# Layer-1 attention: scratch halves for the row-maximum pass, per-use reciprocal buffers, and extra semaphore waits around the shift pipeline

A Trainium2 kernel in raw Bass, reviewed for correctness before it was run.

## The reference

~~~python
import numpy as np
import jax
import jax.numpy as jnp
def _softmax(x, axis=-1):
    return jax.nn.softmax(x, axis=axis)
def _gelu(x):
    return jax.nn.gelu(x, approximate=True)
def _silu(x):
    return jax.nn.silu(x)
def _sigmoid(x):
    return jax.nn.sigmoid(x)
def _layernorm(x, axis=-1, eps=1e-05):
    m = jnp.mean(x, axis=axis, keepdims=True)
    v = jnp.var(x, axis=axis, keepdims=True)
    return (x - m) / jnp.sqrt(v + eps)
def _scatter_add(tgt, idx, src, axis=0):
    return tgt.at[idx].add(src)
def _segment_sum(src, seg, n):
    return jax.ops.segment_sum(src, seg, n)
kernel_name = 'mk_prb_d2_jaxref_r8_964d70'
def setup_inputs(seed: int=0):
    np.random.seed(seed)
    _w = jnp.asarray
    def _L0_attn_setup():
        import jax, jax.numpy as jnp
        import numpy as np
        DIM = 128
        key = jax.random.key(seed)
        kx, kw = jax.random.split(key)
        x = jax.random.normal(kx, (4, 256, DIM), dtype=jnp.float32)
        W_qkv = jax.random.normal(kw, (3 * DIM, DIM), dtype=jnp.float32) * DIM ** (-0.5)
        return {'x': x, 'W_qkv': W_qkv}
    _L0_attn_in = _L0_attn_setup()
    def _L0_ffn_setup():
        import jax, jax.numpy as jnp
        import numpy as np
        from jax import lax
        B, S, D = (4, 256, 128)
        E = 8
        K = 2
        F = 408
        NORM_TOPK = True
        key = jax.random.key(seed)
        ks = jax.random.split(key, 8)
        sd = 0.02
        return {'x': jax.random.normal(ks[0], (B, S, D), jnp.float32), 'gate_w': jax.random.normal(ks[1], (E, D), jnp.float32) * sd, 'gate_b': jnp.zeros((E,), jnp.float32), 'up_w': jax.random.normal(ks[2], (E, F, D), jnp.float32) * sd, 'up_b': jnp.zeros((E, F), jnp.float32), 'gp_w': jax.random.normal(ks[3], (E, F, D), jnp.float32) * sd, 'gp_b': jnp.zeros((E, F), jnp.float32), 'down_w': jax.random.normal(ks[4], (E, D, F), jnp.float32) * sd, 'down_b': jnp.zeros((E, D), jnp.float32)}
    _L0_ffn_in = _L0_ffn_setup()
    def _L1_attn_setup():
        import jax, jax.numpy as jnp
        import numpy as np
        import math
        N_HEAD = 16
        LATENT_RANK = 64
        key = jax.random.key(seed)
        ks = jax.random.split(key, 8)
        B, T, C, H, R = (4, 256, 128, N_HEAD, LATENT_RANK)
        std = 0.02
        return {'hidden_states': jax.random.normal(ks[0], (B, T, C), jnp.float32), 'basis_w': jax.random.normal(ks[1], (R, C), jnp.float32) * std, 'core': jax.random.normal(ks[2], (R, R), jnp.float32) * std, 'head_residual': jax.random.normal(ks[3], (H, R, R), jnp.float32) * (std / 10.0), 'v_w': jax.random.normal(ks[4], (C, C), jnp.float32) * std, 'v_b': jnp.zeros((C,), jnp.float32), 'o_w': jax.random.normal(ks[5], (C, C), jnp.float32) * std, 'o_b': jnp.zeros((C,), jnp.float32)}
    _L1_attn_in = _L1_attn_setup()
    def _L1_ffn_setup():
        import jax, jax.numpy as jnp
        import numpy as np
        E = 8
        TOPK = 2
        def _moe_forward(x, Wg, W1, W2, W3):
            B, S, D = x.shape
            xt = x.reshape(-1, D)
            T = xt.shape[0]
            logits = xt @ Wg.T
            scores = jax.nn.softmax(logits, axis=-1)
            w, idx = jax.lax.top_k(scores, TOPK)
            w = w / (w.sum(axis=-1, keepdims=True) + 1e-20)
            cw = jnp.zeros((T, E), xt.dtype).at[jnp.arange(T)[:, None], idx].add(w)
            h = jax.nn.silu(jnp.einsum('td,ehd->teh', xt, W1)) * jnp.einsum('td,ehd->teh', xt, W3)
            out = jnp.einsum('teh,edh->ted', h, W2)
            y = jnp.einsum('te,ted->td', cw, out)
            return y.reshape(B, S, D)
        key = jax.random.key(seed)
        k0, k1, k2, k3, k4 = jax.random.split(key, 5)
        B, S, D, H = (1, 256, 128, 352)
        scale = 0.02
        x = jax.random.normal(k0, (B, S, D), jnp.float32)
        Wg = jax.random.normal(k1, (E, D), jnp.float32) * scale
        W1 = jax.random.normal(k2, (E, H, D), jnp.float32) * scale
        W2 = jax.random.normal(k3, (E, D, H), jnp.float32) * scale
        W3 = jax.random.normal(k4, (E, H, D), jnp.float32) * scale
        return {'x': x, 'Wg': Wg, 'W1': W1, 'W2': W2, 'W3': W3}
    _L1_ffn_in = _L1_ffn_setup()
    _d = {'L0_attn_x': _L0_attn_in['x'], 'L0_attn_W_qkv': _L0_attn_in['W_qkv'], 'L0_ffn_gate_w': _L0_ffn_in['gate_w'], 'L0_ffn_gate_b': _L0_ffn_in['gate_b'], 'L0_ffn_up_w': _L0_ffn_in['up_w'], 'L0_ffn_up_b': _L0_ffn_in['up_b'], 'L0_ffn_gp_w': _L0_ffn_in['gp_w'], 'L0_ffn_gp_b': _L0_ffn_in['gp_b'], 'L0_ffn_down_w': _L0_ffn_in['down_w'], 'L0_ffn_down_b': _L0_ffn_in['down_b'], 'L1_attn_basis_w': _L1_attn_in['basis_w'], 'L1_attn_core': _L1_attn_in['core'], 'L1_attn_head_residual': _L1_attn_in['head_residual'], 'L1_attn_v_w': _L1_attn_in['v_w'], 'L1_attn_v_b': _L1_attn_in['v_b'], 'L1_attn_o_w': _L1_attn_in['o_w'], 'L1_attn_o_b': _L1_attn_in['o_b'], 'L1_ffn_Wg': _L1_ffn_in['Wg'], 'L1_ffn_W1': _L1_ffn_in['W1'], 'L1_ffn_W2': _L1_ffn_in['W2'], 'L1_ffn_W3': _L1_ffn_in['W3']}
    _x0 = _d['L0_attn_x']
    _d['L0_attn_x'] = jax.random.normal(jax.random.fold_in(jax.random.key(seed), 1), (4, 1024, 128), dtype=_x0.dtype)
    del _x0
    return _d
def reference(L0_attn_x, L0_attn_W_qkv, L0_ffn_gate_w, L0_ffn_gate_b, L0_ffn_up_w, L0_ffn_up_b, L0_ffn_gp_w, L0_ffn_gp_b, L0_ffn_down_w, L0_ffn_down_b, L1_attn_basis_w, L1_attn_core, L1_attn_head_residual, L1_attn_v_w, L1_attn_v_b, L1_attn_o_w, L1_attn_o_b, L1_ffn_Wg, L1_ffn_W1, L1_ffn_W2, L1_ffn_W3):
    def _L0_attn_ref(x, W_qkv):
        import jax, jax.numpy as jnp
        import numpy as np
        DIM = 128
        qkv = jnp.einsum('bnd,ed->bne', x, W_qkv)
        B, N, _ = qkv.shape
        qkv = qkv.reshape(B, N, 3, DIM).transpose(2, 0, 1, 3)
        q, k, v = (qkv[0], qkv[1], qkv[2])
        scale = DIM ** (-0.5)
        attn = jnp.einsum('bnd,bmd->bnm', q * scale, k)
        attn = jax.nn.softmax(attn, axis=-1)
        out = jnp.einsum('bnm,bmd->bnd', attn, v)
        return out
    def _L0_ffn_ref(x, gate_w, gate_b, up_w, up_b, gp_w, gp_b, down_w, down_b):
        import jax, jax.numpy as jnp
        import numpy as np
        from jax import lax
        B, S, D = (4, 256, 128)
        E = 8
        K = 2
        F = 408
        NORM_TOPK = True
        bs, slen, dim = x.shape
        xf = x.reshape(-1, dim)
        N = xf.shape[0]
        scores = jax.nn.softmax(xf @ gate_w.T + gate_b, axis=-1)
        top_w, top_idx = lax.top_k(scores, K)
        if NORM_TOPK:
            top_w = top_w / (top_w.sum(-1, keepdims=True) + 1e-20)
        comb = jnp.zeros((N, E), xf.dtype).at[jnp.arange(N)[:, None], top_idx].add(top_w)
        def step(acc, p):
            uw, ub, gw, gb, dw, db, w = p
            h = jax.nn.silu((xf @ gw.T + gb) * (xf @ uw.T + ub))
            return (acc + w[:, None] * (h @ dw.T + db), None)
        y0 = jnp.zeros_like(xf)
        y, _ = lax.scan(step, y0, (up_w, up_b, gp_w, gp_b, down_w, down_b, comb.T))
        return y.reshape(bs, slen, dim)
    def _L1_attn_ref(hidden_states, basis_w, core, head_residual, v_w, v_b, o_w, o_b):
        import jax, jax.numpy as jnp
        import numpy as np
        import math
        N_HEAD = 16
        LATENT_RANK = 64
        B, T, C = hidden_states.shape
        H = N_HEAD
        R = LATENT_RANK
        head_dim = C // H
        latent = jnp.einsum('btc,rc->btr', hidden_states, basis_w)
        core_sym = 0.5 * (core + core.T)
        centered = head_residual - head_residual.mean(axis=0, keepdims=True)
        head_mats = core_sym[None] / float(H) + centered
        lt = jnp.einsum('btr,hrs->bhts', latent, head_mats)
        att = jnp.einsum('bhts,bus->bhtu', lt, latent) * (1.0 / math.sqrt(R))
        causal = jnp.tril(jnp.ones((T, T), jnp.bool_))
        att = jnp.where(causal[None, None], att, jnp.float32(-jnp.inf))
        att = jax.nn.softmax(att, axis=-1)
        v = (hidden_states @ v_w.T + v_b).reshape(B, T, H, head_dim).transpose(0, 2, 1, 3)
        y = att @ v
        y = y.transpose(0, 2, 1, 3).reshape(B, T, C)
        y = y @ o_w.T + o_b
        return y
    def _L1_ffn_ref(x, Wg, W1, W2, W3):
        import jax, jax.numpy as jnp
        import numpy as np
        E = 8
        TOPK = 2
        def _moe_forward(x, Wg, W1, W2, W3):
            B, S, D = x.shape
            xt = x.reshape(-1, D)
            T = xt.shape[0]
            logits = xt @ Wg.T
            scores = jax.nn.softmax(logits, axis=-1)
            w, idx = jax.lax.top_k(scores, TOPK)
            w = w / (w.sum(axis=-1, keepdims=True) + 1e-20)
            cw = jnp.zeros((T, E), xt.dtype).at[jnp.arange(T)[:, None], idx].add(w)
            h = jax.nn.silu(jnp.einsum('td,ehd->teh', xt, W1)) * jnp.einsum('td,ehd->teh', xt, W3)
            out = jnp.einsum('teh,edh->ted', h, W2)
            y = jnp.einsum('te,ted->td', cw, out)
            return y.reshape(B, S, D)
        return _moe_forward(x, Wg, W1, W2, W3)
    x = L0_attn_x
    xn = _layernorm(x, axis=-1)
    x = x + _L0_attn_ref(xn, L0_attn_W_qkv) + _L0_ffn_ref(xn, L0_ffn_gate_w, L0_ffn_gate_b, L0_ffn_up_w, L0_ffn_up_b, L0_ffn_gp_w, L0_ffn_gp_b, L0_ffn_down_w, L0_ffn_down_b)
    xn = _layernorm(x, axis=-1)
    x = x + _L1_attn_ref(xn, L1_attn_basis_w, L1_attn_core, L1_attn_head_residual, L1_attn_v_w, L1_attn_v_b, L1_attn_o_w, L1_attn_o_b) + _L1_ffn_ref(xn, L1_ffn_Wg, L1_ffn_W1, L1_ffn_W2, L1_ffn_W3)
    return x
_drawn_inputs = setup_inputs
def setup_inputs(seed=0):
    import zlib
    import numpy as np
    out = dict(_drawn_inputs(seed))
    spreads = {'L0_ffn_gate_b': (0.0, 0.1),
     'L0_ffn_up_b': (0.0, 0.8),
     'L0_ffn_gp_b': (0.0, 0.8),
     'L0_ffn_down_b': (0.0, 0.1),
     'L1_attn_v_b': (0.0, 2.0),
     'L1_attn_o_b': (0.0, 0.534)}
    factors = {'L0_ffn_up_w': 7.19,
     'L0_ffn_gp_w': 7.234,
     'L0_ffn_down_w': 6.58,
     'L1_attn_basis_w': 64.0,
     'L1_attn_core': 64.0,
     'L1_attn_head_residual': 64.0,
     'L1_attn_v_w': 28.994,
     'L1_ffn_Wg': 8.0,
     'L1_ffn_W1': 8.0,
     'L1_ffn_W2': 8.0,
     'L1_ffn_W3': 8.0}
    for name, (base, spread) in spreads.items():
        noise = np.random.default_rng([zlib.crc32(name.encode()), seed]).standard_normal(out[name].shape)
        drawn = base * np.exp(spread * noise) if base else spread * noise
        out[name] = jnp.asarray(drawn.astype(out[name].dtype))
    for name, factor in factors.items():
        out[name] = (out[name] * factor).astype(out[name].dtype)
    return out
~~~

## The kernel before

This version failed with a data race:

~~~text
RaceCondition: Single-core race (core 0)
WRITE(gat) without proper synchronization with prior op WRITE(gat) which is DVE instruction #941, but this WRITE is only synchronized with DVE instructions through #936.
Prior Instruction I-7666 : DVE TENSOR_TENSOR_REDUCE_ADD_MAX wait:S[aux_full]>=9 out=[dt.bfloat16@gat_set:[[1024, 128], [1, 128]], dt.float32@maxima1_set:[[96, 128], [1, 1]]] in=[dt.float32@PS_set+3072:[[4096, 128], [1, 128]], dt.bfloat16@late_set+384:[[512, 128], [1, 128]], -300000000000000000000000000000000000000, 1] isa_opcode=174 verify=True op_name=TENSOR_TENSOR_REDUCE_ADD_MAX rd1_en=True subdim=0 shape=CustomDveShape.TTSS imm2=0.0 row=1 perf_max=0 stateful=False 
Current Instruction I-7668 : DVE TENSOR_TENSOR_REDUCE_ADD_MAX wait:S[aux_full]>=10 out=[dt.bfloat16@gat_set:[[1024, 128], [1, 256]], dt.float32@maxima1_set+1:[[96, 128], [1, 1]]] in=[dt.float32@PS_set+3584:[[4096, 128], [1, 256]], dt.bfloat16@late_set+256:[[512, 128], [1, 256]], -300000000000000000000000000000000000000, 1] isa_opcode=174 verify=True op_name=TENSOR_TENSOR_REDUCE_ADD_MAX rd1_en=True subdim=0 shape=CustomDveShape.TTSS imm2=0.0 row=1 perf_max=0 stateful=False 
~~~

Parts that the change does not touch are left out, as marked.

~~~python
from contextlib import ExitStack
import numpy as np
import concourse.bass as bass
from concourse import mybir
F32 = mybir.dt.float32
F16 = mybir.dt.float16
BF16 = mybir.dt.bfloat16
I32 = mybir.dt.int32
U32 = mybir.dt.uint32
ALU = mybir.AluOpType
ACT = mybir.ActivationFunctionType
AX = mybir.AxisListType
P = 128
D = 128
BATCH, SEQ = 4, 1024
NT = BATCH * SEQ // P
TB = SEQ // P
NE = 8
F0, F1 = 408, 352
CH0 = [102] * 4
CH1 = [128, 128, 96]
NTILE = 72
NSLOT = NTILE * P
HEADS, RANK, HD = 16, 64, 8
HG = 4
NG = BATCH * HEADS // HG
EPS = 1e-5
BIG = 1e30
SHIFT = 16.0
def known_below(i, bound):
    return isinstance(i, int) and i < bound
def turn_of(j):
    return j // 2 if isinstance(j, int) else j >> 1
def sequence_of(n):
    return n // TB if isinstance(n, int) else (n >> (TB.bit_length() - 1)).with_bounds(min_val=0, max_val=BATCH - 1)
def tile_loop(eng, count, body, peel=2, tail=2):
    for i in range(peel):
        body(i, i % 2)
    with eng.Fori(peel // 2, (count - tail) // 2) as pair:
        body(2 * pair, 0)
        body(2 * pair + 1, 1)
    for i in range(count - tail, count):
        body(i, i % 2)
def two_layers(nc, a, out):
    with ExitStack() as ctx:
        def sb(name, shape, dt=F32):
            return ctx.enter_context(nc.sbuf_tensor(name, shape, dt))
        def dram(name, shape, dt=F32):
            return nc.dram_tensor(name, shape, dt).ap()
        def sem(name):
            return ctx.enter_context(nc.semaphore(name))
        PS = ctx.enter_context(nc.psum_tensor("PS", [P, 8, 512], F32))
        slots_in = [dram("slots_in0", [NSLOT, D]), dram("slots_in1", [NSLOT, D])]
        slots_out = [dram("slots_out0", [NSLOT, D]), dram("slots_out1", [NSLOT, D])]
        X = sb("X", [P, NT, D])
        XN = sb("XN", [P, NT, D])
# ... lines 57 to 77 left out
        ye = sb("ye", [P, 2, D])
        gat = sb("gat", [P, 4, D])
        ARENA = 30400
        arena = sb("arena", [P, ARENA])
# ... lines 82 to 94 left out
        RT = [carve(NT * NE).rearrange("p (n e) -> p n e", e=NE) for _ in range(6)]
# ... lines 96 to 108 left out
        lat = carve(BATCH * SEQ)
        lat_hi = carve(BATCH * SEQ // 2, F16)
        lat_lo = carve(BATCH * SEQ // 2, F16)
        v9 = carve(NT * HEADS * (HD + 1)).rearrange("p (n h c) -> p n h c", h=HEADS, c=HD + 1)
        lt_hl = carve(2 * HG * SEQ // 2, F16).rearrange("p (k h t) -> p k h t", k=2, h=HG)
        lt_hm = carve(2 * HG * SEQ // 2, F16).rearrange("p (k h t) -> p k h t", k=2, h=HG)
        prob1 = [carve(HG * w).rearrange("p (h t) -> p h t", h=HG) for w in (SEQ, SEQ - P)]
        V_COLS = TB * HG * (HD + 1)
# ... lines 117 to 120 left out
        wq = sb("wq", [P, 3 * D + NE])
        gb = sb("gb", [P, NE])
        heads_fixed = sb("heads_fixed", [P, 2, HG * RANK])
        q_fixed = heads_fixed[:, 0, :].rearrange("p (k t) -> p k t", k=2)
        nmax = sb("nmax", [P, 2])
        den = sb("den", [P, 2])
        rden = sb("rden", [P, 2])
        wv1 = sb("wv1", [P, D + NE])
        basis = sb("basis", [P, P])
        vb = sb("vb", [P, D])
        ob = sb("ob", [P, D])
        ow = sb("ow", [P, D])
        lg1 = sb("lg1", [P, NT, NE])
        heads = sb("heads", [P, HEADS, RANK])
        late = sb("late", [P, 512], BF16)
        late16 = sb("late16", [P, P], BF16)
        ident16 = sb("ident16", [P, P], BF16)
        identh = sb("identh", [P, P], F16)
        junk = gat[:].rearrange("p a b -> p (a b)").bitcast(BF16)
        maxima1 = sb("maxima1", [P, 2, HG, 12])
        shift = sb("shift", [P, 2, 2, HG, TB], F16)
        shiftT = sb("shiftT", [2 * HG * TB, 2, P], F16)
        rden1 = sb("rden1", [P, 4, HG])
        y_fixed = xn_fixed
        yT = xnT
        o_tmp = ye
        block_sems = {}
        def S(name):
            if name not in block_sems:
                block_sems[name] = sem(name)
            return block_sems[name]
        loaded_x = S("loaded_x")
        loaded_w0 = S("loaded_w0")
        loaded_w1 = S("loaded_w1")
        W1_LOADS = 11
        loaded_moe = [S("loaded_moe0"), S("loaded_moe1")]
        zeroed = S("zeroed")
        names = ("stats mv var sd rstd xs_ready xn_ready xn_t xt_ready proj ev_act ev_dve route route_act "
                 "route_pe routed scattered xe_t xeT_ready up_done pre_ready hid_ready hid_t "
                 "hidT_ready dn_done ye_ready gat_used half_sum both_ready").split()
        L = [{n: S(n + str(l)) for n in names} for l in range(2)]
# ... lines 162 to 186 left out
        def route_pool(pool, l):
# ... lines 188 to 197 left out
            for n in range(NT):
                if n >= 2:
                    pool.wait_ge(s["gat_used"], n - 1)
                for c in range(2):
                    pool.indirect_dma_start(
                        out=gat[:, 2 * (n % 2) + c, :], out_offset=None, in_=slots_out[l],
                        in_offset=bass.IndirectOffsetOnAxis(ap=slot[l][c][:, n:n + 1], axis=0),
                    ).then_inc(s["gathered"][n % 2], 16)
        def proj_pe(pe, l):
# ... lines 207 to 212 left out
            def project(n, k):
                pe.wait_ge(s["xt_ready"], n + 1)
                if not known_below(n, 2):
                    pe.wait_ge(s["ev_act"], n - 1)
                    pe.wait_ge(s["ev_dve"], n - 1)
                bank = PS[:, 2 + k, :]
                if l == 0:
                    pe.matmul(bank[:, 0:P], wq[:, D:2 * D], xnT[:, k, :], start=True, stop=True)
                    pe.matmul(bank[:, P:2 * P], wq[:, 0:D], xnT[:, k, :], start=True, stop=True)
                else:
                    pe.matmul(bank[:, 0:P], basis[:], xnT[:, k, :], start=True, stop=True)
                rows = wq[:, 2 * D:3 * D + NE] if l == 0 else wv1[:]
                pe.matmul(PS[:, 4 + k, 0:D + NE], xnT[:, k, :], rows,
# ... lines 226 to 436 left out
        def norm_dve(dve, l):
            s = L[l]
            for n in range(NT):
                ins = dve.bn_stats(stats[:, n, :], X[:, n, :])
            ins.then_inc(s["stats"], 1)
            dve.wait_ge(s["stats"], 1)
            for n in range(NT):
                ins = dve.bn_aggr(mean_var[:, n, :], stats[:, n, :])
            ins.then_inc(s["mv"], 1)
            dve.wait_ge(s["mv"], 1)
            dve.tensor_scalar(std[:], mean_var[:, :, 1], EPS, None, ALU.add).then_inc(s["var"], 1)
            dve.wait_ge(s["sd"], 1)
            dve.reciprocal(rstd[:], std[:]).then_inc(s["rstd"], 1)
            dve.wait_ge(s["rstd"], 1)
        def proj_dve(dve, l):
            s = L[l]
            def normalise(n, k):
                if not known_below(n, 2):
                    dve.wait_ge(s["xn_t"], n - 1)
                for dst, done in ((xn_fixed[:, k, :], "xs_ready"), (XN[:, bass.ds(n, 1), :], "xn_ready")):
                    dve.tensor_scalar(dst, X[:, bass.ds(n, 1), :], mean_var[:, bass.ds(n, 1), 0],
                                      rstd[:, bass.ds(n, 1)], ALU.subtract, ALU.mult).then_inc(s[done], 1)
            def copy_v(n, k):
                dve.wait_ge(s["proj"], n + 1)
                if l == 1:
                    dve.tensor_tensor(v9[:, bass.ds(n, 1), :, 0:HD],
                                      PS[:, 4 + k, 0:D].rearrange("p (o h c) -> p o h c", o=1, h=HEADS),
                                      vb[:].rearrange("p (o h c) -> p o h c", o=1, h=HEADS), ALU.add)
                    dve.tensor_copy(lg1[:, bass.ds(n, 1), :], PS[:, 4 + k, D:D + NE].unsqueeze(1))
                    dve.wait_ge(s["ev_act"], n + 1)
                    dve.tensor_tensor(lat_lo[0:RANK, bass.ds(n * P, P)], PS[0:RANK, 2 + k, 0:P],
# ... lines 468 to 477 left out
        def route_dve(dve, l):
            s = L[l]
            count = [0]
            def link(ins):
                count[0] += 1
                ins.then_inc(s["route"], 1)
                dve.wait_ge(s["route"], count[0])
            def wide(t):
                return t[:].unsqueeze(2).to_broadcast([P, NT, NE])
            def over_tiles(t):
                return t[:].unsqueeze(1).to_broadcast([P, NT, NE])
            rel, ex, tmp, hot1, chosen, hot2 = RT
            top, first, second, e2, z, tot = r_small
# ... lines 491 to 500 left out
            link(dve.tensor_scalar(tmp[:], rel[:], 0.0, None, ALU.is_ge))
            link(dve.tensor_tensor(tmp[:], tmp[:], over_tiles(iota_e), ALU.mult))
            link(dve.tensor_reduce(first[:], tmp[:], AX.X, ALU.min))
            link(dve.tensor_tensor(hot1[:], over_tiles(iota_e), wide(first), ALU.is_equal))
            link(dve.scalar_tensor_tensor(out=ex[:].rearrange("p n e -> p (n e)"),
                                          in0=hot1[:].rearrange("p n e -> p (n e)"), scalar=-BIG,
                                          in1=rel[:].rearrange("p n e -> p (n e)"), op0=ALU.mult, op1=ALU.add))
            dve.tensor_reduce(second[:], ex[:], AX.X, ALU.max).then_inc(s["route_act"], 1)
            dve.wait_ge(s["route_act"], 4)
            link(dve.tensor_tensor(tmp[:], ex[:], wide(second), ALU.is_equal))
            link(dve.tensor_tensor(tmp[:], tmp[:], over_tiles(iota_e), ALU.mult))
            link(dve.tensor_reduce(first[:], tmp[:], AX.X, ALU.min))
            link(dve.tensor_tensor(hot2[:], over_tiles(iota_e), wide(first), ALU.is_equal))
            dve.tensor_tensor(chosen[:], hot1[:], hot2[:], ALU.add).then_inc(s["route_pe"], 1)
            link(dve.reciprocal(z[:], z[:]))
            link(dve.tensor_tensor(e2[:], e2[:], z[:], ALU.mult))
            link(dve.scalar_tensor_tensor(out=tot[:], in0=z[:], scalar=1e-20, in1=e2[:], op0=ALU.add, op1=ALU.add))
            link(dve.reciprocal(tot[:], tot[:]))
            link(dve.tensor_tensor(w_top[l][0][:], z[:], tot[:], ALU.mult))
            link(dve.tensor_tensor(w_top[l][1][:], e2[:], tot[:], ALU.mult))
            dve.wait_ge(s["route_pe"], 2)
            link(dve.tensor_copy(rel[:].rearrange("p n e -> p (n e)"), PS[:, 5, 0:NT * NE]))
# ... lines 523 to 532 left out
            link(dve.tensor_tensor(rel[:].rearrange("p n e -> p (n e)").rearrange("p (e n) -> p e n", e=NE),
                                   total[:].unsqueeze(2).to_broadcast([P, NE, NT]),
                                   steps128[:].unsqueeze(1).to_broadcast([P, NE, NT]), ALU.is_gt))
            link(dve.tensor_reduce(n_tiles[:], rel[:].rearrange("p n e -> p (n e)").rearrange("p (e n) -> p e n", e=NE),
                                   AX.X, ALU.add))
# ... lines 538 to 543 left out
            link(dve.tensor_tensor(nxt[:], ends[:], n_tiles[:], ALU.subtract))
            link(dve.tensor_scalar(nxt[:], nxt[:], float(P), None, ALU.mult))
            link(dve.tensor_tensor(src[:], src[:], over_tiles(nxt), ALU.add))
            link(dve.tensor_tensor(r_map[:], tile_no[:].unsqueeze(2).to_broadcast([P, NTILE, NE]),
                                   ends[:].unsqueeze(1).to_broadcast([P, NTILE, NE]), ALU.is_ge))
            link(dve.tensor_reduce(r_tile[:], r_map[:], AX.X, ALU.add))
            link(dve.tensor_scalar(expert_of[l][:], r_tile[:], float(NE - 1), None, ALU.min))
            for c, hot in enumerate((hot1, hot2)):
                link(dve.tensor_tensor(rel[:], hot[:], src[:], ALU.mult))
                link(dve.tensor_reduce(tot[:], rel[:], AX.X, ALU.add))
                ins = dve.tensor_copy(slot[l][c][:], tot[:])
                if c == 0:
                    link(ins)
            ins.then_inc(s["routed"], 1)
        def attention0_dve(dve):
            def maxima(n, k):
# ... lines 560 to 569 left out
            def add(n, k):
                dve.wait_ge(exp_done, n + 1)
                dve.reciprocal(rden[:, k:k + 1], den[:, k:k + 1]).then_inc(rden_done, 1)
                dve.wait_ge(rden_done, n + 1)
                dve.wait_ge(pv_done, n + 1)
                dve.scalar_tensor_tensor(out=X[:, bass.ds(n, 1), :], in0=PS[:, 6 + k, 0:D].unsqueeze(1), scalar=rden[:, k:k + 1],
                                         in1=X[:, bass.ds(n, 1), :], op0=ALU.mult, op1=ALU.add).then_inc(x_att0, 1)
            def step(n, k):
                if not (isinstance(n, int) and n == NT - 1):
# ... lines 579 to 585 left out
        def moe_dve(dve, l):
            s = L[l]
            FW = F0 if l == 0 else F1
            dve.wait_ge(loaded_moe[l], 16 * 4)
            def biased_product(j, k):
                if l == 1:
# ... lines 592 to 594 left out
                    dve.tensor_tensor(hid[:, k, 0:FW], pre[:, k, 0:FW], PS[:, 2 * k + 1, 0:FW],
                                      ALU.mult).then_inc(s["hid_ready"], 1)
                    return
                e = dve.value_load(expert_of[l][0:1, bass.ds(j, 1)], min_val=0, max_val=NE - 1)
# ... lines 599 to 605 left out
                if not known_below(j, 2):
                    dve.wait_ge(s["hid_ready"], j - 1)
                dve.tensor_tensor(pre[:, k, :], both[:, 0, :], both[:, 1, :], ALU.mult).then_inc(s["pre_ready"], 1)
            def add_bias(j, k):
                if l == 1:
# ... lines 611 to 617 left out
                if not known_below(j, 2):
                    dve.wait_ge(s["ye_stored"][k], 16 * turn_of(j))
                dve.tensor_tensor(ye[:, k, :].unsqueeze(1), PS[:, 6 + k, 0:D].unsqueeze(1), b_dn[:, bass.ds(e, 1), :],
                                  ALU.add).then_inc(s["ye_ready"], 1)
            def step(j, k):
# ... lines 623 to 629 left out
        def combine_dve(dve, l):
            s = L[l]
            for n in range(NT):
                dve.wait_ge(s["gathered"][n % 2], 32 * (n // 2 + 1))
                dve.scalar_tensor_tensor(out=X[:, n, :], in0=gat[:, 2 * (n % 2), :], scalar=w_top[l][0][:, n:n + 1],
                                         in1=X[:, n, :], op0=ALU.mult, op1=ALU.add).then_inc(s["half_sum"], 1)
                dve.wait_ge(s["half_sum"], n + 1)
                ins = dve.scalar_tensor_tensor(out=X[:, n, :], in0=gat[:, 2 * (n % 2) + 1, :],
                                               scalar=w_top[l][1][:, n:n + 1], in1=X[:, n, :],
                                               op0=ALU.mult, op1=ALU.add)
                ins.then_inc(s["gat_used"], 1)
        (x_att1, aux_full, aux_free, lt_hi_done, lt_ready, head_fixed, v_ready, score_done, exp1_done, pv1_done,
         oT_ready, max_ready, shiftT_ready, shift_loaded0, shift_loaded1, y_done, y_ready, y_t, yT_ready, o_done,
         chain1, hm_ready, const1) = (
            S(n) for n in ("x_att1 aux_full aux_free lt_hi_done lt_ready head_fixed v_ready score_done exp1_done "
                           "pv1_done oT_ready max_ready shiftT_ready shift_loaded0 shift_loaded1 y_done y_ready y_t "
                           "yT_ready o_done chain1 hm_ready const1").split())
        shift_loaded = [shift_loaded0, shift_loaded1]
        BLOCKS = [(i, 0, i) for i in range(4)] + [x for i in range(4, TB) for x in ((i, 0, 4 + i), (i, 1, i))]
        MAX_USES = HG * len(BLOCKS)
        LT_USES = 4
        OUT_USES = 2
        BEFORE = 2 * LT_USES + MAX_USES + 1
        STEP_USES = MAX_USES + 1 + LT_USES + OUT_USES
        SPREAD = [3] * 3 + [2] * 12 + [2, 1, 1, 1, 1, 1, 1, 1, 2, 1, 1, 1, 1]
        def uses_before(q):
            return BEFORE + STEP_USES * q - (LT_USES if isinstance(q, int) and q == NG - 1 else 0)
        def group_of(q):
            if isinstance(q, int):
                return q // (HEADS // HG), q % (HEADS // HG)
            b = (q >> 2).with_bounds(min_val=0, max_val=BATCH - 1)
            return b, (q & 3).with_bounds(min_val=0, max_val=HEADS // HG - 1)
        def has(q, lead):
            return not (isinstance(q, int) and q + lead > NG - 1)
        def aux_bank(parity, offset):
            return 6 + (BEFORE + STEP_USES * parity + offset) % 2
        def head_matrices_dve(dve):
            c = [0]
            def link(ins):
                c[0] += 1
                ins.then_inc(hm_ready, 1)
                dve.wait_ge(hm_ready, c[0])
            dve.memset(heads[RANK:P, :, :], 0.0)
            link(dve.tensor_reduce(head_mean[:], heads[0:RANK, :, :].rearrange("p h s -> p s h"), AX.X, ALU.add))
            link(dve.tensor_tensor(core[:, 0, :], core[:, 0, :], core[:, 1, :], ALU.add))
            link(dve.tensor_scalar(core[:, 0, :], core[:, 0, :], 0.5 / HEADS, None, ALU.mult))
            link(dve.scalar_tensor_tensor(out=core[:, 0, :], in0=head_mean[:], scalar=-1.0 / HEADS,
                                          in1=core[:, 0, :], op0=ALU.mult, op1=ALU.add))
            link(dve.tensor_tensor(heads[0:RANK, :, :], heads[0:RANK, :, :],
                                   core[:, 0, :].unsqueeze(1).to_broadcast([RANK, HEADS, RANK]), ALU.add))
        def prepare1_dve(dve):
            dve.memset(lat_lo[RANK:RANK + 2, :], 1.0).then_inc(const1, 1)
            dve.wait_ge(const1, 1)
            dve.memset(lat_lo[RANK:RANK + 1, :], SHIFT)
            dve.memset(v9[:, :, :, HD:HD + 1], 1.0)
            dve.memset(v_rows, 0.0).then_inc(const1, 1)
        def attention1_pe(pe):
            pe.wait_ge(hm_ready, 5)
            pe.wait_ge(L[1]["ev_act"], NT)
            pe.wait_ge(L[1]["ev_dve"], NT)
            pe.wait_ge(L[1]["routed"], 1)
            def fill(u, products):
                if not known_below(u, 2):
                    pe.wait_ge(aux_free, u - 1)
                products().then_inc(aux_full, 1)
            def latent_heads(q, k, u, bank):
                b, _ = group_of(q)
                pe.wait_ge(head_fixed, q + 1)
                for pair in range(2):
                    for c in range(2):
                        o = 2 * pair + c
                        fill(u + o, lambda: pe.matmul(
                            PS[:, bank(o), :], heads_fixed[:, k, pair * P:(pair + 1) * P],
                            lat[:, bass.ds(b * SEQ + c * 512, 512)], start=True, stop=True))
            def block(q, k, u, bank, n):
                b, _ = group_of(q)
                h, (i, c, _) = n // len(BLOCKS), BLOCKS[n % len(BLOCKS)]
                width = min(512, (i + 1) * P - 512 * c)
                if n == 0:
                    pe.wait_ge(lt_ready, q + 1)
                fill(u, lambda: pe.matmul(PS[:, bank, 0:width], lt_hl[:, k, h, i * P:(i + 1) * P],
                                          lat_hi[:, bass.ds(b * SEQ + c * 512, width)], start=True, stop=True))
            def turn_shift(q, k, u, bank):
                pe.wait_ge(max_ready, 3 * (q + 1))
                fill(u, lambda: pe.transpose(PS[0:2 * HG * TB, bank, 0:P // 2].bitcast(F16),
                                             shift[:, k, :, :, :].rearrange("p r h i -> p (r h i)"), identh[:]))
            def scores(q, k, j, h):
                b, _ = group_of(q)
                n = q * (TB * HG) + j * HG + h
                if j == 0 and h == 0:
                    pe.wait_ge(shift_loaded[k], 16 * (turn_of(q) + 1))
                if not known_below(n, 2):
                    pe.wait_ge(exp1_done, n - 1)
                keys = bass.ds(b * SEQ + j * P, P)
                for c, width in enumerate([min(512, (TB - j) * P), (TB - j) * P - 512]):
                    if width <= 0:
                        continue
                    where = PS[:, 2 * (h % 2) + c, 0:width]
                    queries = slice(j * P + 512 * c, j * P + 512 * c + width)
                    pe.matmul(where, lat_hi[:, keys], lt_hl[:, k, h, queries], start=True, stop=False)
                    mm = pe.matmul(where, lat_lo[0:RANK + 2, keys], lt_hm[0:RANK + 2, k, h, queries],
                                   start=False, stop=(c == 1))
                    if c == 0:
                        mm = pe.matmul(where[:, 0:P], ident16[:], late16[:], start=False, stop=True)
                mm.then_inc(score_done, 1)
            def values(q, k, j):
# ... lines 736 to 740 left out
                for c in range(2):
# ... lines 742 to 744 left out
                    for h in range(HG):
                        v0 = (j * HG + h) * (HD + 1)
                        mm = pe.matmul(PS[32 * h:32 * h + 32, 4 + c, lo - 512 * c:hi - 512 * c],
                                       v_rows[:, k, v0:v0 + 32], prob1[j % 2][:, h, lo - j * P:hi - j * P],
                                       start=(j == 0), stop=(j == TB - 1 or (c == 0 and j == 3)),
                                       tile_position=(0, 32 * h))
                mm.then_inc(pv1_done, 1)
            def turn_out(q, u, bank):
                pe.wait_ge(oT_ready, q + 1)
                for o in range(OUT_USES):
                    def four():
                        for i in range(4):
                            mm = pe.transpose(PS[:, bank(o), i * P:(i + 1) * P],
                                              oT[:, (4 * o + i) * P:(4 * o + i + 1) * P], ident[:])
                        return mm
                    fill(u + o, four)
            def step(q, k):
                u = uses_before(q)
# ... lines 763 to 777 left out
                if has(q, 2):
                    latent_heads(q + 2, k, u + n, lambda o: aux_bank(k, n + o))
                    n += LT_USES
                turn_out(q, u + n, lambda o: aux_bank(k, n + o))
            for q in range(2):
                latent_heads(q, q, q * LT_USES, lambda o: 6 + o % 2)
            for n in range(MAX_USES):
                block(0, 0, 2 * LT_USES + n, 6 + n % 2, n)
# ... lines 786 to 806 left out
        def attention1_act(act):
            act.wait_ge(hm_ready, 5)
            act.wait_ge(const1, 2)
            act.wait_ge(L[1]["ev_dve"], NT)
# ... lines 811 to 816 left out
            def fix_values(q, k):
# ... lines 818 to 820 left out
                act.activation(v_fixed[k], v9[:, bass.ds(b * TB, TB), bass.ds(g * HG, HG), :],
                               ACT.Copy).then_inc(v_ready, 1)
            def latent_hi(q, k, u, bank):
                for pair in range(2):
                    for c in range(2):
                        o = 2 * pair + c
                        act.wait_ge(aux_full, u + o + 1)
                        for half in range(2):
                            rows = slice(64 * half, 64 * half + 64)
                            ins = act.activation(lt_hl[rows, k, 2 * pair + half, c * 512:(c + 1) * 512],
                                                 PS[rows, bank(o), :], ACT.Copy)
                        ins.then_inc(lt_hi_done, 1)
            def exps(q, k, j, h):
                n = q * (TB * HG) + j * HG + h
                act.wait_ge(score_done, n + 1)
                if h == 0 and not (isinstance(q, int) and q * TB + j < 2):
                    act.wait_ge(pv1_done, q * TB + j - 1)
                width = (TB - j) * P
                act.activation(prob1[j % 2][:, h, 0:width],
                               PS[:, 2 * (h % 2):2 * (h % 2) + 2, :].rearrange("p a b -> p (a b)")[:, 0:width],
                               ACT.Exp, scale=RANK ** -0.5).then_inc(exp1_done, 1)
            def step(q, k):
# ... lines 843 to 849 left out
                if has(q, 2):
                    n = MAX_USES + 1
                    latent_hi(q + 2, k, uses_before(q) + n, lambda o: aux_bank(k, n + o))
                    fix_values(q + 2, k)
            for q in range(2):
                fix_heads(q, q)
                fix_values(q, q)
                latent_hi(q, q, q * LT_USES, lambda o: 6 + o % 2)
            tile_loop(act, NG, step)
            project_out_act(act)
        def project_out_act(act):
            act.wait_ge(aux_free, uses_before(NG - 1) + OUT_USES)
            def fix(n, k):
                if not known_below(n, 2):
# ... lines 864 to 877 left out
        def attention1_dve(dve):
            dve.wait_ge(L[1]["scattered"], 16 * 2 * NT)
            def latent_lo(q, k, u, bank):
                for pair in range(2):
                    for c in range(2):
                        o = 2 * pair + c
                        cols = slice(c * 512, (c + 1) * 512)
                        dve.wait_ge(lt_hi_done, LT_USES * q + o + 1)
                        for half in range(2):
                            h = 2 * pair + half
                            rows, others = slice(64 * half, 64 * half + 64), slice(64 - 64 * half, 128 - 64 * half)
                            ins = dve.tensor_tensor(lt_hl[others, k, h, cols], PS[rows, bank(o), :],
                                                    lt_hl[rows, k, h, cols], ALU.subtract)
                        ins.then_inc(aux_free, 1)
                for h in range(HG):
                    rows = slice(64 * (h % 2), 64 * (h % 2) + 64)
                    ins = dve.tensor_copy(lt_hm[0:RANK, k, h, :], lt_hl[rows, k, h, :])
                ins.then_inc(lt_ready, 1)
            def block(q, k, u, bank, n):
                h, (i, c, column) = n // len(BLOCKS), BLOCKS[n % len(BLOCKS)]
                width = min(512, (i + 1) * P - 512 * c)
                dve.wait_ge(aux_full, u + 1)
                accum = maxima1[:, k, h, column:column + 1]
                if column < TB:
                    ins = dve.tensor_tensor_reduce(junk[:, 0:width], PS[:, bank, 0:width], late[:, 512 - width:512],
                                                   1.0, -3e38, ALU.add, ALU.max, accum)
                else:
                    ins = dve.tensor_reduce(accum, PS[:, bank, 0:width], AX.X, ALU.max)
                ins.then_inc(aux_free, 1)
            def prepare_shift(q, k):
                dve.wait_ge(aux_free, uses_before(q - 1) + MAX_USES if not isinstance(q, int) or q > 0
                            else 2 * LT_USES + MAX_USES)
                m = maxima1[:, k, :, :]
                dve.tensor_tensor(m[:, :, 4:8], m[:, :, 4:8], m[:, :, 8:12], ALU.max).then_inc(max_ready, 1)
                dve.wait_ge(max_ready, 3 * q + 1)
                dve.tensor_scalar(shift[:, k, 0, :, :], m[:, :, 0:TB], -1.0 / SHIFT, None,
                                  ALU.mult).then_inc(max_ready, 1)
                dve.wait_ge(max_ready, 3 * q + 2)
                dve.scalar_tensor_tensor(out=shift[:, k, 1, :, :], in0=shift[:, k, 0, :, :], scalar=-SHIFT,
                                         in1=m[:, :, 0:TB], op0=ALU.mult, op1=ALU.subtract).then_inc(max_ready, 1)
            def copy_shiftT(q, k, u, bank):
                dve.wait_ge(aux_full, u + 1)
                if not known_below(q, 2):
                    dve.wait_ge(shift_loaded[k], 16 * turn_of(q))
                dve.tensor_copy(shiftT[:, k, :], PS[0:2 * HG * TB, bank, 0:P // 2].bitcast(F16))\
                   .then_inc(aux_free, 1)
            def outputs(q, u, bank):
                b, g = group_of(q)
                for o in range(OUT_USES):
                    dve.wait_ge(aux_full, u + o + 1)
                    o4 = PS[:, bank(o), :].rearrange("p (i h c) -> p i h c", i=4, h=HG)
                    dve.reciprocal(rden1[:], o4[:, :, :, HD]).then_inc(chain1, 1)
                    dve.wait_ge(chain1, OUT_USES * q + o + 1)
                    ins = dve.tensor_tensor(
                        y1[:, bass.ds(b * TB + 4 * o, 4), bass.ds(g * HG * HD, HG * HD)]
                        .rearrange("p i (h c) -> p i h c", h=HG), o4[:, :, :, 0:HD],
                        rden1[:].unsqueeze(3).to_broadcast([P, 4, HG, HD]), ALU.mult)
                    ins.then_inc(aux_free, 1)
            def step(q, k):
                u = uses_before(q)
                n = 0
                if has(q, 1):
                    for n in range(MAX_USES):
                        block(q + 1, 1 - k, u + n, aux_bank(k, n), n)
                    n = MAX_USES
                    prepare_shift(q + 1, 1 - k)
                    copy_shiftT(q + 1, 1 - k, u + n, aux_bank(k, n))
                    n += 1
                if has(q, 2):
                    latent_lo(q + 2, k, u + n, lambda o: aux_bank(k, n + o))
                    n += LT_USES
                outputs(q, u + n, lambda o: aux_bank(k, n + o))
            for q in range(2):
                latent_lo(q, q, q * LT_USES, lambda o: 6 + o % 2)
            for n in range(MAX_USES):
                block(0, 0, 2 * LT_USES + n, 6 + n % 2, n)
            prepare_shift(0, 0)
            copy_shiftT(0, 0, BEFORE - 1, 6 + (BEFORE - 1) % 2)
            tile_loop(dve, NG, step)
            project_out_dve(dve)
        def project_out_dve(dve):
            def step(n, k):
                dve.wait_ge(o_done, n + 1)
                dve.tensor_tensor(o_tmp[:, k, :], PS[:, 2 + k, 0:D], ob[:], ALU.add).then_inc(y_done, 1)
                dve.wait_ge(y_done, n + 1)
                dve.tensor_tensor(X[:, bass.ds(n, 1), :], X[:, bass.ds(n, 1), :], o_tmp[:, k, :].unsqueeze(1),
                                  ALU.add).then_inc(x_att1, 1)
            tile_loop(dve, NT, step)
        def attention1_sp(sp):
            def step(q, k):
                sp.wait_ge(aux_free, BEFORE if isinstance(q, int) and q == 0 else uses_before(q - 1) + MAX_USES + 1)
                sp.wait_ge(lt_ready, q + 1)
                sp.dma_start(lt_hm[RANK:RANK + 2, k, :, :].rearrange("r h t -> r (h t)")
                             .rearrange("r (m t) -> r m t", t=P), shiftT[:, k, :]).then_inc(shift_loaded[k], 16)
            tile_loop(sp, NG, step)
        block = ctx.enter_context(nc.Block())
        @block.sync
        def _(sp):
            sp.dma_start(X[:], a["x"].rearrange("(n p) d -> p n d", p=P)).then_inc(loaded_x, 16)
            sp.dma_start(ident[:], a["ident"]).then_inc(loaded_w0, 16)
            sp.dma_start(wq[:], a["wqkvg"]).then_inc(loaded_w0, 16)
            sp.dma_start(gb[:], a["gate_b"].partition_broadcast(P)).then_inc(loaded_w0, 16)
            sp.dma_start(before[:], a["before"]).then_inc(loaded_w0, 16)
            sp.dma_start(iota_e[:], a["iota_e"].partition_broadcast(P)).then_inc(loaded_w0, 16)
            sp.dma_start(steps128[:], a["steps128"].partition_broadcast(P)).then_inc(loaded_w0, 16)
            sp.dma_start(tile_no[:], a["tile_no"].partition_broadcast(P)).then_inc(loaded_w0, 16)
            for dst, name in ((wv1, "wv1"), (basis, "basis"), (ow, "ow"), (core, "core"), (late, "late"),
                              (late16, "late16"), (ident16, "ident16"), (identh, "identh")):
                sp.dma_start(dst[:], a[name]).then_inc(loaded_w1, 16)
            sp.dma_start(heads[0:RANK, :, :], a["heads"]).then_inc(loaded_w1, 16)
# ... lines 988 to 1007 left out
        def _(pool):
            nc.gpsimd.memset(gat[:], 0.0).then_inc(S("zero_tile"), 1)
            pool.wait_ge(S("zero_tile"), 1)
            for l in range(2):
                pool.dma_start(slots_in[l].rearrange("(p n c) d -> p n (c d)", p=P, c=4),
                               gat[:].rearrange("p a b -> p (a b)").unsqueeze(1)
                               .to_broadcast([P, NTILE // 4, 4 * D])).then_inc(zeroed, 16)
            pool.wait_ge(zeroed, 32)
            route_pool(pool, 0)
# ... lines 1017 to 1062 left out
INPUTS = ("L0_attn_x L0_attn_W_qkv L0_ffn_gate_w L0_ffn_gate_b L0_ffn_up_w L0_ffn_up_b L0_ffn_gp_w L0_ffn_gp_b "
          "L0_ffn_down_w L0_ffn_down_b L1_attn_basis_w L1_attn_core L1_attn_head_residual L1_attn_v_w L1_attn_v_b "
          "L1_attn_o_w L1_attn_o_b L1_ffn_Wg L1_ffn_W1 L1_ffn_W2 L1_ffn_W3").split()
def laid_out(i):
# ... lines 1067 to 1082 left out
    row, col = np.arange(P)[:, None], np.arange(P)[None]
    a["late"] = np.concatenate([np.zeros((P, 3 * P), f32), np.where(col > row, f32(-BIG), f32(0))], 1).astype(mybir.dt.np(BF16))
    a["late16"] = np.where(row > col, f32(-BIG), f32(0)).astype(mybir.dt.np(BF16))
    a["ident16"] = np.eye(P).astype(mybir.dt.np(BF16))
# ... lines 1087 to 1093 left out
def build(arrays):
    import concourse.bacc as bacc
    nc = bacc.Bacc("TRN2", target_bir_lowering=False, num_devices=1, dynamic_dma_scratch_size=4096)
    ins = {n[3:]: nc.dram_tensor(n, v.shape, mybir.dt.from_np(v.dtype), kind="ExternalInput").ap()
           for n, v in arrays.items()}
    out = nc.dram_tensor("out", (BATCH * SEQ, D), F32, kind="ExternalOutput").ap()
    two_layers(nc, ins, out)
    return nc
def kernel(**inputs):
# ... lines 1103 to 1107 left out
~~~

## The change

The row-maximum blocks on the Vector engine dump an unwanted elementwise result into a scratch view of `gat`, and consecutive blocks wrote the same bytes with nothing ordering them. The change splits that view into two halves chosen by the PSUM bank, and makes each block wait on `aux_free` for the use two places earlier. It gives the softmax reciprocals `rden1` one slot per output use. It also adds an already satisfied wait, `stand_alone`, before the masked reduce and the fp16 shift transpose and in the shift DMA's wait list.

~~~diff
--- before.py
+++ after.py
@@ -21,8 +21,9 @@
 CH1 = [128, 128, 96]
 NTILE = 72
 NSLOT = NTILE * P
 HEADS, RANK, HD = 16, 64, 8
+OUT_USES = 2
 HG = 4
 NG = BATCH * HEADS // HG
 EPS = 1e-5
 BIG = 1e30
@@ -135,13 +136,13 @@
         late = sb("late", [P, 512], BF16)
         late16 = sb("late16", [P, P], BF16)
         ident16 = sb("ident16", [P, P], BF16)
         identh = sb("identh", [P, P], F16)
-        junk = gat[:].rearrange("p a b -> p (a b)").bitcast(BF16)
+        junk = gat[:].rearrange("p a b -> p (a b)").bitcast(BF16).rearrange("p (k c) -> p k c", k=2)
         maxima1 = sb("maxima1", [P, 2, HG, 12])
         shift = sb("shift", [P, 2, 2, HG, TB], F16)
         shiftT = sb("shiftT", [2 * HG * TB, 2, P], F16)
-        rden1 = sb("rden1", [P, 4, HG])
+        rden1 = sb("rden1", [P, OUT_USES, 4, HG])
         y_fixed = xn_fixed
         yT = xnT
         o_tmp = ye
         block_sems = {}
@@ -647,9 +648,8 @@
         shift_loaded = [shift_loaded0, shift_loaded1]
         BLOCKS = [(i, 0, i) for i in range(4)] + [x for i in range(4, TB) for x in ((i, 0, 4 + i), (i, 1, i))]
         MAX_USES = HG * len(BLOCKS)
         LT_USES = 4
-        OUT_USES = 2
         BEFORE = 2 * LT_USES + MAX_USES + 1
         STEP_USES = MAX_USES + 1 + LT_USES + OUT_USES
         SPREAD = [3] * 3 + [2] * 12 + [2, 1, 1, 1, 1, 1, 1, 1, 2, 1, 1, 1, 1]
         def uses_before(q):
@@ -682,8 +682,10 @@
             dve.wait_ge(const1, 1)
             dve.memset(lat_lo[RANK:RANK + 1, :], SHIFT)
             dve.memset(v9[:, :, :, HD:HD + 1], 1.0)
             dve.memset(v_rows, 0.0).then_inc(const1, 1)
+        def stand_alone(eng):
+            eng.wait_ge(hm_ready, 5)
         def attention1_pe(pe):
             pe.wait_ge(hm_ready, 5)
             pe.wait_ge(L[1]["ev_act"], NT)
             pe.wait_ge(L[1]["ev_dve"], NT)
@@ -710,9 +712,9 @@
                 fill(u, lambda: pe.matmul(PS[:, bank, 0:width], lt_hl[:, k, h, i * P:(i + 1) * P],
                                           lat_hi[:, bass.ds(b * SEQ + c * 512, width)], start=True, stop=True))
             def turn_shift(q, k, u, bank):
                 pe.wait_ge(max_ready, 3 * (q + 1))
-                fill(u, lambda: pe.transpose(PS[0:2 * HG * TB, bank, 0:P // 2].bitcast(F16),
+                fill(u, lambda: stand_alone(pe) or pe.transpose(PS[0:2 * HG * TB, bank, 0:P // 2].bitcast(F16),
                                              shift[:, k, :, :, :].rearrange("p r h i -> p (r h i)"), identh[:]))
             def scores(q, k, j, h):
                 b, _ = group_of(q)
                 n = q * (TB * HG) + j * HG + h
@@ -898,9 +900,12 @@
                 width = min(512, (i + 1) * P - 512 * c)
                 dve.wait_ge(aux_full, u + 1)
                 accum = maxima1[:, k, h, column:column + 1]
                 if column < TB:
-                    ins = dve.tensor_tensor_reduce(junk[:, 0:width], PS[:, bank, 0:width], late[:, 512 - width:512],
+                    if not known_below(u, 2):
+                        dve.wait_ge(aux_free, u - 1)
+                    stand_alone(dve)
+                    ins = dve.tensor_tensor_reduce(junk[:, bank - 6, 0:width], PS[:, bank, 0:width], late[:, 512 - width:512],
                                                    1.0, -3e38, ALU.add, ALU.max, accum)
                 else:
                     ins = dve.tensor_reduce(accum, PS[:, bank, 0:width], AX.X, ALU.max)
                 ins.then_inc(aux_free, 1)
@@ -925,14 +930,14 @@
                 b, g = group_of(q)
                 for o in range(OUT_USES):
                     dve.wait_ge(aux_full, u + o + 1)
                     o4 = PS[:, bank(o), :].rearrange("p (i h c) -> p i h c", i=4, h=HG)
-                    dve.reciprocal(rden1[:], o4[:, :, :, HD]).then_inc(chain1, 1)
+                    dve.reciprocal(rden1[:, o, :, :], o4[:, :, :, HD]).then_inc(chain1, 1)
                     dve.wait_ge(chain1, OUT_USES * q + o + 1)
                     ins = dve.tensor_tensor(
                         y1[:, bass.ds(b * TB + 4 * o, 4), bass.ds(g * HG * HD, HG * HD)]
                         .rearrange("p i (h c) -> p i h c", h=HG), o4[:, :, :, 0:HD],
-                        rden1[:].unsqueeze(3).to_broadcast([P, 4, HG, HD]), ALU.mult)
+                        rden1[:, o, :, :].unsqueeze(3).to_broadcast([P, 4, HG, HD]), ALU.mult)
                     ins.then_inc(aux_free, 1)
             def step(q, k):
                 u = uses_before(q)
                 n = 0
@@ -965,8 +970,9 @@
             tile_loop(dve, NT, step)
         def attention1_sp(sp):
             def step(q, k):
                 sp.wait_ge(aux_free, BEFORE if isinstance(q, int) and q == 0 else uses_before(q - 1) + MAX_USES + 1)
+                stand_alone(sp)
                 sp.wait_ge(lt_ready, q + 1)
                 sp.dma_start(lt_hm[RANK:RANK + 2, k, :, :].rearrange("r h t -> r (h t)")
                              .rearrange("r (m t) -> r m t", t=P), shiftT[:, k, :]).then_inc(shift_loaded[k], 16)
             tile_loop(sp, NG, step)
~~~

## The check

The check is the build for the chip, then a run in the instruction-level simulator with its race detector on. The run must end, and the outputs must be finite and agree with the reference within bounds. The ways it can end:

A. it passes
B. a data race: two accesses to the same memory (SBUF, PSUM or DRAM) that nothing orders, a PSUM bank conflict among them
C. a semaphore race: a wait that different increments can meet, or an increment or clear that is not ordered with a wait and can change what the wait sees
D. deadlock or hang: instructions wait on each other for ever, whether the build finds the cycle, the simulator stops, or the run times out
E. NaN or inf turns up in an output or on the way
F. wrong values: finite, but they differ from the reference by more than the check allows
G. a read of memory that was never written or still holds another tile's data, or an access out of bounds
H. the build refuses the kernel: no space, an operand or instruction that the hardware rules do not allow, or a check of the builder such as low-precision accumulation
I. the chip stops the program with an error

## The review, before the run

**Scratch `junk` (the reported race).** Only blocks with `column < TB` write it.
- `gat` holds 4·128 fp32, which is 1024 bf16, so each half is 512 elements. The widest write is 512, so the halves do not overlap.
- The half is `bank - 6`, and bank parity must follow use parity. `MAX_USES` = 4·12 = 48, `BEFORE` = 57 and `STEP_USES` = 55. `aux_bank(k, n)` takes the parity of 57+55k+n, and u is 57+55q+n with k = q mod 2. The `- LT_USES` for the last group is even. The parities agree on every trip.
- The previous writer of the same half is therefore use u-2 or earlier.
- `dve.wait_ge(aux_free, u - 1)` covers uses 0 to u-2. Every `aux_free` increment comes from DVE in program order, one per use, so the wait names exactly those uses.
- The first block has u = 8 and waits for 7, which `latent_lo` has already supplied. DVE never waits on a later increment of its own.

**Other accesses to `gat`.** Layer-0 gathers and combine reads come much earlier, behind waits. The old run accepted the first junk write. Layer-1 gathers follow MoE work that depends on later DVE instructions.

**`rden1`.** The multiply of use o reads a slot that a later `reciprocal` overwrites.
- With `[:, o]`, the next write to a slot is 55 uses later in steady state.
- The tight case is q=14 to q=15, where the slot returns after two uses. The `reciprocal` waits on `aux_full` for use U, and PE filled U only after `aux_free >= U-1`, so the reader at U-2 is done.
- `chain1` at `OUT_USES * q + o + 1` still orders `reciprocal` before the multiply.

**`stand_alone`.** `head_matrices_dve` links five instructions, so `hm_ready` reaches 5 and stays there. It can neither block nor be met by differing increments. It returns None, so `stand_alone(pe) or pe.transpose(...)` hands `fill` the transpose. Its purpose is not evident from the code, but it cannot remove order.

**`maxima1` and `shift`.** All blocks are awaited in `prepare_shift`: 56 for q=0, otherwise `uses_before(q-1)+48`. The three `max_ready` steps are waited as 3q+1, 3q+2 and 3(q+1). Reuse two groups later follows PE's transpose through `aux_full`.

**`shiftT` and `lt_hm` rows 64–65.** SP waits for the copy's `aux_free`: 57 for q=0, then `uses_before(q-1)+49`. The next DVE copy into slot k waits for `shift_loaded[k]` at 16·turn, which is exactly the number of earlier DMAs on that slot. Two DMAs never share one semaphore in flight.

**`lt_hl` and `lt_hm` rows 0–63.** ACT overwrites slot k only after all exps of group q, hence after its scores. DVE follows through `lt_hi_done`.

**PSUM.** Banks 6 and 7 alternate under `aux_full`/`aux_free`. Score pairs 0–1 and 2–3 are guarded by `exp1_done >= n-1`. ACT and DVE read a latent bank one after the other.

**Build.** `OUT_USES` is now a module constant and no local assignment shadows it. `bank` is a Python int at every call of `block`. `rden1` grows by only 64 bytes per partition. The symbolic `u - 1` is a form PE already uses.

**Numerics.** The causal mask, the two-row shift (16·fp16(-m/16) plus its residue) and the fp16 hi/lo split are unchanged. The residue's rounding is common to a query row and cancels in softmax.

**Least trusted.** The old run stopped at the second maximum block, so its trace does not vouch for scores, `values`, `turn_out`, the output projection or layer-1 MoE. Some of their waits lie in omitted lines: the `oT` and `v_fixed` guards, and PE's wait before reusing banks 4–5. In the first bank of a score group, the matmul with the final `stop` writes only the first 128 columns. In the visible part, same-engine reuse such as `o_tmp` is ordered: `y_done` for n-1 lies after the add of n-2. No open hazard was found.

Chances: A 0.57, B 0.20, C 0.03, D 0.05, E 0.02, F 0.06, G 0.03, H 0.03, I 0.01.

Forecast: A.

## The result

The version passed the check.

## Why

**The scratch `junk`, which decided the earlier run.** In the earlier report, `wait:S[aux_full]>=9` belongs to use 8, the first block (8 latent uses precede it), and `>=10` to use 9, the second. Both wrote `gat_set` from its start. The first ran at #941, and the second was ordered only behind #936. That fits the code: PE's `fill` for use 9 had waited for `aux_free >= 8`, meaning uses 0 to 7. The last increment there belongs to the last subtraction of `latent_lo`, and four `tensor_copy` instructions follow it before the first block.

So order on this path lags by two uses, while the old scratch came back after one. The new view has two halves chosen by `bank - 6`. The same half returns after two uses at the earliest, and `dve.wait_ge(aux_free, u - 1)` names exactly uses 0 to u-2.

By the same count, PE's own `pe.wait_ge(aux_free, u - 1)` in `fill` already passes that order on through `aux_full`. The halves therefore carry the repair, and the new DVE wait looks redundant. No run separates the two. A wait for u + 1 in its place would make DVE wait for its own later increment and hang.

**Parity of the halves.** In the loop, u is 57 + 55q + n, and `aux_bank(k, n)` uses 57 + 55k + n with k equal to q mod 2, so the parities agree. The four uses dropped from the last group keep the parity. An odd correction there would have broken the bank alternation that PE and DVE share.

**Size.** The report prints a row of 1024 bf16 elements for `gat`. Each half has 512, and the widest block is 512, so the fit is exact.

**`rden1`.** The old single buffer was rewritten by the second output's `reciprocal`. PE filled that use U after `aux_free >= U - 1`, which does not cover the multiply of use U-1 that still reads the buffer. This hazard has the same shape one use apart. The earlier run stopped before reaching it, so whether it would have been reported is not known.

With `rden1[:, o, :, :]` the tightest return is from q=14 to q=15. Group 14 uses 876 and 877, and group 15 uses 878 and 879. The `reciprocal` of use 878 comes after PE saw `aux_free >= 877`, which includes use 876. Use 879 follows 877 in the same way.

**`stand_alone`.** `link` runs five times in `head_matrices_dve`, so `hm_ready` stops at 5 and the wait is met. A wait for 6 would never end. The function returns nothing, so `stand_alone(pe) or pe.transpose(...)` reaches the transpose. Had it returned the wait object, a truthy value would have skipped the transpose.

**What is not settled.** The report shows a wait riding on the reduce itself, and after the change the wait nearest to it is the satisfied one. Whether that mattered is not run. The omitted lines are vouched for only by the pass as a whole.

## On a chip

The report shows the masked maximum as a custom Vector operation (`shape=CustomDveShape.TTSS`, `row=1`), and nothing shown says that a chip's micro-op tables hold that program. The Trainium skill, "ScalarE: Activation LUTs", gives a measured error of up to 165 ULP for `exp` on trn2, for inputs in [1, 2).

## The review in hindsight

The forecast was right. The deciding step was to set the parity of `bank - 6` against the use number, and then match the distance of two uses to `aux_free >= u - 1`. The q=14 to q=15 case for `rden1` was also found and closed correctly through PE's `fill`.

One point is missing, though the step itself was right. The review applied PE's `fill` wait to `rden1` but not to `junk`, where it credited the new DVE wait. The same line shows that the two halves alone already match the existing order, and the #936 in the report agrees. It also did not say that the old single `rden1` had the same hazard one use apart, which explains that part of the change.

It called the purpose of `stand_alone` not evident, though the report's `wait:` field offers a lead: waits can ride on the instruction that follows. None of this touches the verdict.

## What to carry to other kernels

An output that nobody reads is still a write: the earlier run failed on two discarded results of one engine landing on the same bytes. When a scratch buffer is rotated, count how many uses the existing semaphores lag, and check that no slot comes back sooner than that, counted in the use numbers that the semaphore counts; here the bank's parity follows that number. The Trainium skill, "VectorE: DVE Perf Modes", gives a related warning for a read after a write: measured on trn2, a Vector instruction can read stale data that the instruction just before it wrote when no semaphore stands between them. It reports no measurement of two writes to the same bytes.
